# A change to a kernel

A Trainium2 kernel in raw Bass. Each change is traced through the code before it is run; then its result is given, and at the end why.

## The inputs

From the reference program:

~~~python
kernel_name = 'mk_lm_tower_d2_tok_ids256_r4_93718d'
~~~

The reference program's inputs, by name, type and shape:

~~~text
x: int32 [32, 512]
L0_tok_freq_bands: float32 [32]
L0_tok_w1: float32 [64, 128]
L0_tok_b1: float32 [128]
L0_tok_gamma: float32 [128]
L0_tok_beta: float32 [128]
L0_tok_w2: float32 [128, 64]
L0_tok_b2: float32 [64]
L0_attn_w_qkv: float32 [64, 192]
L0_attn_b_qkv: float32 [192]
L0_attn_w_proj: float32 [64, 64]
L0_attn_b_proj: float32 [64]
L0_ffn_router_w: float32 [8, 64]
L0_ffn_w1: float32 [8, 64, 64]
L0_ffn_b1: float32 [8, 64]
L0_ffn_w2: float32 [8, 64, 64]
L0_ffn_b2: float32 [8, 64]
L1_attn_Wqkv: float32 [64, 192]
L1_attn_bqkv: float32 [192]
L1_ffn_Wr: float32 [64, 8]
L1_ffn_br: float32 [8]
L1_ffn_W1: float32 [8, 64, 64]
L1_ffn_b1: float32 [8, 64]
L1_ffn_g1: float32 [8, 64]
L1_ffn_be1: float32 [8, 64]
L1_ffn_m1: float32 [8, 64]
L1_ffn_v1: float32 [8, 64]
L1_ffn_W2: float32 [8, 64, 64]
L1_ffn_b2: float32 [8, 64]
L1_ffn_g2: float32 [8, 64]
L1_ffn_be2: float32 [8, 64]
L1_ffn_m2: float32 [8, 64]
L1_ffn_v2: float32 [8, 64]
L1_ffn_Wo: float32 [8, 64, 64]
L1_ffn_bo: float32 [8, 64]
~~~

## The kernel

This version passes the check below. Parts that the changes do not touch are left out, as marked.

~~~python
from contextlib import ExitStack
import numpy as np
import concourse.bass as bass
from concourse import mybir
F32 = mybir.dt.float32
F32R = mybir.dt.float32r
BF16 = mybir.dt.bfloat16
I32 = mybir.dt.int32
ALU = mybir.AluOpType
ACT = mybir.ActivationFunctionType
AX = mybir.AxisListType.X
NB, T, D = 32, 512, 64
NP = NB // 2
HID = 2 * D
NF = D // 2
NE = 8
EP = NE // 2
NH, DH = 8, 8
HL = NH // 2
ROUTES = 32
KW, DIL = 31, 2
TG = T // DIL
QT = 32
NT = TG // QT
WIN = 64
LN_EPS = 1e-5
BN_EPS = 1e-3
NEG = -1.0e30
# ... lines 29 to 35 stand in the diff
_at = 0
for _name, _n in CONST_PARTS:
    CONST_AT[_name] = (_at, _n)
    _at += _n
CONST_COLS = _at
FIRST_CONST = CONST_AT["center"][0]
def constants():
    c = {}
# ... lines 44 to 50 stand in the diff
    c["dft"] = dft.reshape(4, 128, 2 * NF).transpose(1, 0, 2).reshape(128, -1)
    step = np.float32(2.0 * np.pi / T)
    shift = (step * np.arange(T, dtype=np.float32)[None, :]) * np.arange(NF, dtype=np.float32)[:, None]
    shift = shift.astype(np.float64)
    c["shift"] = np.concatenate([np.cos(shift), np.sin(shift)] * 2, 0)
    k, q = np.arange(128)[:, None], np.arange(128)[None, :]
    c["decay"] = np.where(q >= k, np.power(float(np.float32(ALPHA)), np.maximum(q - k, 0)), 0.0) / np.sqrt(D)
    c["chunk_q"] = np.broadcast_to(np.power(float(np.float32(ALPHA)), q + 1) / np.sqrt(D), (128, 128))
    c["chunk_k"] = np.power(float(np.float32(ALPHA)), 127 - k)
    mask = np.full((4, QT, WIN), NEG)
    for kind, tile in enumerate((0, 1, 2, NT - 1)):
        for r in range(QT):
            first = min(max(tile * QT + r - KW // 2, 0), TG - KW) - window_start(tile)
            mask[kind, r, first:first + KW] = 0.0
    c["winmask"] = np.tile(mask.transpose(1, 0, 2).reshape(QT, -1), (4, 1))
    c["headmask"] = np.kron(np.ones((4, 1)), np.kron(np.eye(HL), np.ones((DH, 1))))
    v = np.zeros((128, 18))
    v[:WIN, 0:8] = v[WIN:2 * WIN, 8:16] = 1.0
    v[:WIN, 16] = v[WIN:2 * WIN, 17] = 1.0
    c["vmask"] = v
    c["rank"] = np.broadcast_to(np.arange(NE, 0, -1), (128, NE))
    pick = np.zeros((4, ROUTES, EP, 128))
    for e in range(NE):
        pick[:, [e, NE + e], e // 2, (e % 2) * 64:(e % 2) * 64 + 64] = 1.0
    c["pick"] = pick.reshape(128, -1)
    parts = np.zeros((4, ROUTES, 2))
    parts[:, 0:2 * NE, 0] = parts[:, 2 * NE:3 * NE, 1] = 1.0
    c["moe_b2"] = parts.reshape(128, 2)
    return np.ascontiguousarray(np.concatenate([c[n] for n, _ in CONST_PARTS], 1).astype(np.float32))
class Buffers:
    pass
def allocate(nc, ctx):
    s = Buffers()
    def sb(name, shape, dt=F32):
        return ctx.enter_context(nc.sbuf_tensor(name, shape, dt))
    s.const = sb("const", [128, CONST_COLS])
    s.h = sb("h", [128, NP, T])
    s.z = sb("z", [128, NB, T])
    s.pick = sb("pick_r", [128, EP, 128], F32R)
    s.winmask = sb("winmask_b", [128, 4, HL, WIN], BF16)
    s.ident_b = sb("ident_b", [128, 128], BF16)
    s.shift = sb("shift_r", [128, T], F32R)
    s.w1s = sb("tok_w1s", [128, HID])
    s.phase = sb("tok_phase", [128, NB])
    s.tok_bias = sb("tok_bias", [128, NB])
    s.tok_w2 = sb("tok_w2", [128, D])
    s.a0_wqk = sb("a0_wqk", [128, 2, 128])
# ... lines 98 to 112 left out
    s.f1_w = s.z[:, NP:NP + EP, :]
    s.f1_r = s.z[:, NP + EP, :]
    s.feat = sb("feat", [128, T])
    s.bn_diag = s.feat[:].rearrange("p (e n) -> p e n", e=EP)
    s.raw = sb("raw", [128, 128 + EP * D + 3 * (NE + EP)])
    at = 0
    def part(*shape):
        nonlocal at
        n = int(np.prod(shape))
# ... lines 122 to 126 left out
    s.loaded = ctx.enter_context(nc.semaphore("loaded"))
    s.bn_ready = ctx.enter_context(nc.semaphore("bn_ready"))
    s.eps = sb("eps", [128, 1])
# ... lines 130 to 141 left out
def const(s, name, rows=128):
    at, n = CONST_AT[name]
    return s.const[0:rows, at:at + n]
# ... lines 145 to 150 left out
def later_loads(s, a):
    experts = lambda t, e: t.rearrange("p (e d) -> p e d", e=e)
    loads = []
    for e2 in range(2):
        n = 64 * e2
        hf = slice(n, n + 64)
# ... lines 157 to 187 left out
def prepare(nc, s, a):
    with ExitStack() as ctx:
        def sb(name, shape, dt=F32):
            return ctx.enter_context(nc.sbuf_tensor(name, shape, dt))
        def sem(name):
            return ctx.enter_context(nc.semaphore(name))
        x_in = sb("x_in", [NB, T], I32)
        signal = sb("signal", [NB, T])
        signal_t = sb("signal_t", [128, 4, NB])
        spec = sb("spec", [NB, 2, NF])
        spec_sq = sb("spec_sq", [NB, 2, NF])
        power = sb("power", [NB, NF])
        is_zero = sb("is_zero", [NB, NF])
        mag = sb("mag", [NB, NF])
        inv = sb("inv", [NB, NF])
        sincos = sb("sincos", [NB, 4, NF])
        mag_t = sb("mag_t", [NF + 1, NB])
        w1m = sb("w1m", [NF + 1, HID])
        rowsum = sb("rowsum", [128, 2])
        ps = [ctx.enter_context(nc.psum_tensor(f"prep_ps{n}", [128, 512], F32)) for n in range(5)]
# ... lines 208 to 210 left out
        block = ctx.enter_context(nc.Block())
        w1 = a["L0_tok_w1"]
        SIGNAL, SIGNAL_T, POWER, SINCOS, MAG_T = 1, 11, 17, 22, 24
        w1_loads = [(w1m[0:NF, :], w1[0:NF, :]), (w1m[NF:NF + 1, :], a["L0_tok_b1"].rearrange("(p n) -> p n", p=1))]
        w1_loads += [(s.w1s[32 * n:32 * n + 32, :], w1[NF:D, :]) for n in range(4)]
        w1_loads += [(s.cols[0:NF, COLS["freq"]:COLS["freq"] + 1], column(a["L0_tok_freq_bands"]))]
# ... lines 217 to 231 left out
        def _(sc):
            sc.dma_start(s.const[:, 0:FIRST_CONST], a["const"][:, 0:FIRST_CONST]).then_inc(const_loaded, 16)
# ... lines 234 to 242 left out
        def _(te):
            te.wait_ge(const_loaded, 16)
            te.wait_ge(dve, SIGNAL)
            for c in range(4):
                nc.tensor.transpose(ps[0][:, c * NB:(c + 1) * NB], signal[:, c * 128:(c + 1) * 128],
                                    const(s, "ident", NB)[:, 0:NB]).then_inc(pe, 1)
            te.wait_ge(dve, SIGNAL_T)
            dft = const(s, "dft").rearrange("p (c n) -> p c n", c=4)
# ... lines 251 to 254 left out
            nc.tensor.transpose(ps[2][:, 0:NB], sincos[:].rearrange("p a b -> p (a b)"),
                                const(s, "ident", NB)[:, 0:NB]).then_inc(pe, 1)
            nc.tensor.transpose(ps[3][0:NF, 0:NB], mag[:], const(s, "ident", NB)[:, 0:NB]).then_inc(pe, 1)
            te.wait_ge(dve, MAG_T)
            nc.tensor.matmul(ps[4][:, 0:NB], w1m[:], mag_t[:], start=True, stop=True).then_inc(pe, 1)
# ... lines 260 to 293 left out
            step(v.tensor_copy(s.shift[:], const(s, "shift")))
# ... lines 295 to 307 left out
            step(v.tensor_tensor(s.shift[up, :], const(s, "shift")[up, :], s.shift[up, :].bitcast(F32), ALU.subtract))
# ... lines 309 to 336 left out
    step(p.tensor_copy(s.ident_b[:], const(s, "ident")))
# ... lines 338 to 347 left out
def done(n):
    return n + (1 + CREDITS)
def give_credits(eng, *semaphores):
    for sem in semaphores:
        eng.sem_inc(sem, CREDITS)
def row(t, n):
    return t[:, bass.ds(n, 1), :].rearrange("p a b -> p (a b)")
class Step:
# ... lines 356 to 359 left out
    def of(self, size):
        return self.turn * (self.unroll // size) + self.offset // size
def staggered(eng, count, unroll, *stages):
    most = max(lead for lead, _ in stages)
    for n in range(-most, 0):
        for lead, stage in stages:
            if n + lead >= 0:
                stage(Step(0, n + lead, unroll))
    last = max(1, -(-most // unroll))
    turns = count // unroll - last
    with eng.Fori(0, turns) as turn:
        for k in range(unroll):
            for lead, stage in stages:
                stage(Step(turn, k + lead, unroll))
    for k in range(last * unroll):
        for lead, stage in stages:
            if k + lead < last * unroll:
                stage(Step(turns, k + lead, unroll))
def unrolled(count, unroll, *stages):
    most = max(lead for lead, _ in stages)
    for n in range(-most, count):
        for lead, stage in stages:
            if 0 <= n + lead < count:
                stage(Step((n + lead) // unroll, (n + lead) % unroll, unroll))
def pool_copy(nc, s, out, in_):
    ones = s.one[:] if len(in_.shape) == 2 else s.one[:].unsqueeze(2)
    return nc.gpsimd.tensor_tensor(out, in_, ones.broadcast_to(in_.shape), ALU.mult)
def spectral_norm(nc, s, a):
    with ExitStack() as ctx:
        def sb(name, shape, dt=F32):
            return [ctx.enter_context(nc.sbuf_tensor(f"sn_{name}{k}", shape, dt)) for k in range(4)]
        def ps(name):
            return [ctx.enter_context(nc.psum_tensor(f"sn_{name}{k}", [128, T], F32)) for k in range(4)]
        def sem(name):
            return ctx.enter_context(nc.semaphore("sn_" + name))
        loads = later_loads(s, a)
        wh, wl = sb("wh", [128, HID], F32R), sb("wl", [128, HID], F32R)
        sq, ln, rstd = sb("sq", [128, T]), sb("ln", [128, T]), sb("rstd", [128, T])
        hid, var = ps("hid"), ps("var")
        s_wh, s_wl, s_hid, s_sq, s_var, s_ln, s_rstd, s_z = [sem(x) for x in ("wh", "wl", "hid", "sq", "var", "ln", "rstd", "z")]
        block = ctx.enter_context(nc.Block())
        @block.gpsimd
        def _(pool):
            give_credits(pool, s_wh)
            def weights(at):
# ... lines 405 to 408 left out
                nc.gpsimd.tensor_tensor(wh[k][:], s.w1s[:], phase.broadcast_to([128, HID]), ALU.mult).then_inc(s_wh, 1)
            staggered(nc.gpsimd, NB, 4, (0, weights))
# ... lines 411 to 418 left out
        def _(te):
            give_credits(te, s_hid, s_var)
            def hidden(at):
                n, k = at.n, at.k
                te.wait_ge(s_wl, done(n))
                te.wait_ge(s_z, done(n - 4))
                nc.tensor.matmul(hid[k][:], wh[k][:], s.shift[:], start=True, stop=False)
                nc.tensor.matmul(hid[k][:], wl[k][:], s.shift[:], start=False, stop=True).then_inc(s_hid, 1)
            def variance(at):
                n, k = at.n, at.k
                te.wait_ge(s_sq, done(n))
                te.wait_ge(s_ln, done(n - 4))
                nc.tensor.matmul(var[k][:], const(s, "mean128"), sq[k][:], start=True, stop=True).then_inc(s_var, 1)
            staggered(nc.tensor, NB, 4, (2, variance), (4, hidden))
        @block.scalar
        def _(sc):
            sc.preload_act_table_set("natural_log_exp_and_others")
            give_credits(sc, s_sq, s_ln, s_rstd)
            def squares(at):
                n, k = at.n, at.k
                sc.wait_ge(s_hid, done(n))
                sc.wait_ge(s_var, done(n - 4))
                nc.scalar.activation(sq[k][:], hid[k][:], ACT.Square, bias=s.tok_bias[:, bass.ds(n, 1)]).then_inc(s_sq, 1)
            def logarithm(at):
                n, k = at.n, at.k
                sc.wait_ge(s_var, done(n))
                sc.wait_ge(s_rstd, done(n - 4))
                nc.scalar.activation(ln[k][:], var[k][:], ACT.Ln, bias=s.eps[:]).then_inc(s_ln, 1)
            def root(at):
                n, k = at.n, at.k
                sc.wait_ge(s_ln, done(n))
                sc.wait_ge(s_z, done(n - 4))
                nc.scalar.activation(rstd[k][:], ln[k][:], ACT.Exp, scale=-0.5).then_inc(s_rstd, 1)
            staggered(nc.scalar, NB, 4, (0, root), (1, logarithm), (3, squares))
            sc.wait_ge(s.bn_ready, 2)
            nc.scalar.activation(s.bn_scale, s.bn_var, ACT.Ln).then_inc(s.bn_ready, 1)
            sc.wait_ge(s.bn_ready, 3)
            nc.scalar.activation(s.bn_scale, s.bn_scale, ACT.Exp, scale=-0.5).then_inc(s.bn_ready, 1)
        @block.vector
        def _(ve):
            give_credits(ve, s_z, s_wl)
            def low(at):
# ... lines 461 to 463 left out
                nc.vector.scalar_tensor_tensor(out=wl[k][:], in0=s.w1s[:], scalar=s.phase[:, bass.ds(n, 1)], in1=wh[k][:].bitcast(F32),
                                               op0=ALU.mult, op1=ALU.subtract).then_inc(s_wl, 1)
            def normalise(at):
                n, k = at.n, at.k
                ve.wait_ge(s_rstd, done(n))
                nc.vector.scalar_tensor_tensor(out=row(s.z, n), in0=hid[k][:], scalar=s.tok_bias[:, bass.ds(n, 1)],
                                               in1=rstd[k][:], op0=ALU.add, op1=ALU.mult).then_inc(s_z, 1)
            staggered(nc.vector, NB, 4, (4, low), (0, normalise))
def tokenizer_output(nc, s):
    with ExitStack() as ctx:
        g = [ctx.enter_context(nc.sbuf_tensor(f"to_g{k}", [128, 2, T], F32)) for k in range(4)]
        y = [ctx.enter_context(nc.psum_tensor(f"to_y{k}", [128, T], F32)) for k in range(4)]
        p_scale, p_bias = [ctx.enter_context(nc.psum_tensor("to_" + x, [128, 512], F32)) for x in ("scale", "bias")]
        s_g, s_y, s_h, s_derived, s_last, s_scaled = [ctx.enter_context(nc.semaphore("to_" + x)) for x in ("g", "y", "h", "derived", "last", "scaled")]
        block = ctx.enter_context(nc.Block())
        @block.scalar
        def _(sc):
            give_credits(sc, s_g)
            def gelu(at):
                sc.wait_ge(s_y, done(at.n - 4))
                nc.scalar.activation(g[at.k][:], s.z[:, bass.ds(at.n * 2, 2), :], ACT.Gelu, scale=col(s, "gamma"),
                                     bias=col(s, "beta")).then_inc(s_g, 1)
            staggered(nc.scalar, NP, 4, (0, gelu))
        @block.gpsimd
        def _(pool):
            n = [0]
            def step(ins):
                ins.then_inc(s_derived, 1)
                n[0] += 1
                pool.wait_ge(s_derived, n[0])
            derive_weights(nc, s, step)
        @block.tensor
        def _(te):
            give_credits(te, s_y)
            def product(at):
                te.wait_ge(s_g, done(at.n))
                te.wait_ge(s_h, done(at.n - 4))
                nc.tensor.matmul(y[at.k][0:64, :], s.tok_w2[:], g[at.k][:, 0, :], start=True, stop=True)
                nc.tensor.matmul(y[at.k][64:128, :], s.tok_w2[:], g[at.k][:, 1, :], start=True, stop=True).then_inc(s_y, 1)
            staggered(nc.tensor, NP, 4, (0, product))
            nc.tensor.matmul(p_bias[:, 0:1], s.a0_wp[:], col(s, "a0_bv"), start=True, stop=True).then_inc(s_last, 1)
            te.wait_ge(s_derived, BN_DIAG)
            nc.tensor.matmul(p_scale[:], const(s, "mean128"), s.feat[:], start=True, stop=True).then_inc(s_last, 1)
        @block.vector
        def _(ve):
            give_credits(ve, s_h)
            def bias(at):
                ve.wait_ge(s_y, done(at.n))
                nc.vector.tensor_scalar(row(s.h, at.n), y[at.k][:], col(s, "tok_b2"), None, ALU.add).then_inc(s_h, 1)
            staggered(nc.vector, NP, 4, (0, bias))
            ve.wait_ge(s_last, 1)
            nc.vector.tensor_tensor(col(s, "a0_bp"), p_bias[:, 0:1], col(s, "a0_bp"), ALU.add)
            ve.wait_ge(s_last, 2)
            w2 = s.f1_w2[:].rearrange("p a b -> p (a b)")
            nc.vector.scalar_tensor_tensor(out=w2, in0=p_scale[:], scalar=float(HID), in1=w2, op0=ALU.mult, op1=ALU.mult)
            nc.vector.memset(s.feat[:], 0.0).then_inc(s_scaled, 1)
            ve.wait_ge(s_scaled, 1)
def window_buffers(nc, ctx):
# ... lines 522 to 569 stand in the diff
                for t in windows:
                    nc.gpsimd.memset(t[:], 0.0).then_inc(s_feat, 1)
                pool.wait_ge(s_feat, 2)
                for t in windows:
                    sums = t[:, :, :, :, 16:18].rearrange("p a b c d -> p (a b c) d")
                    nc.gpsimd.tensor_tensor(sums, sums, const(s, "vmask")[:, 16:18].unsqueeze(1).broadcast_to([128, 2 * NT * NH, 2]), ALU.add)\
                        .then_inc(s_feat, 1)
                pool.wait_ge(s_feat, 4)
            if features:
                give_credits(pool, s_feat)
                def add(at):
                    pool.wait_ge(s_z, done(at.n))
                    pool.wait_ge(s_feat, done(at.n - 1))
                    nc.gpsimd.tensor_tensor(s.feat[:], s.feat[:], row(s.z, at.n), ALU.add).then_inc(s_feat, 1)
                staggered(nc.gpsimd, NP, 4, (0, add))
def neighbourhood_attention(nc, s, v):
    with ExitStack() as ctx:
        def sb(name, shape, dt=F32, n=2):
            return [ctx.enter_context(nc.sbuf_tensor(f"na_{name}{k}", shape, dt)) for k in range(n)]
        def ps(name, shape, n=1):
            return [ctx.enter_context(nc.psum_tensor(f"na_{name}{k}", shape, F32)) for k in range(n)]
        def sem(name):
            return ctx.enter_context(nc.semaphore("na_" + name))
        TURNS = 2 * NP
        GROUPS = 2 * 2 * HL
        kblk = [s.z[:, NP + HL * k:NP + HL * k + HL, :].rearrange("p h (two t) -> p h two t", two=2) for k in range(2)]
        q, kk = sb("q", [128, 2, TG]), sb("k", [128, 2, TG])
        e, et, rowmax = sb("e", [128, GROUPS, WIN]), sb("et", [128, GROUPS // 2, 128]), sb("rowmax", [128, GROUPS])
        rden = sb("rden", [128, GROUPS, 2], n=1)[0]
        on, ot = sb("on", [128, 2, 2, 2, D]), sb("ot", [128, 2, TG])
        p_s = ps("ps", [128, 2, 2, HL * WIN], 2)
        p_t, p_o, p_m = ps("pt", [128, GROUPS // 2, 128])[0], ps("po", [128, 512])[0], ps("pm", [128, 512])[0]
        s_q, s_qd, s_k, s_kd, s_blk, s_v, s_vd, s_score, s_max, s_diff, s_e, s_et, s_etd, s_o, s_rden, s_on, s_ot, s_otd, s_out, s_h = [
            sem(x) for x in ("q", "qd", "k", "kd", "blk", "v", "vd", "score", "max", "diff", "e", "et", "etd", "o", "rden", "on", "ot", "otd", "out", "h")]
        block = ctx.enter_context(nc.Block())
        @block.gpsimd
        def _(pool):
            give_credits(pool, s_blk)
            def keys_by_head(at):
                if at.k == 0:
                    j = at.of(2)
                    pool.wait_ge(s_kd, done(j))
                    pool.wait_ge(s_score, done(2 * j - 3))
                    for h in range(HL):
                        ins = nc.gpsimd.tensor_tensor(kblk[j % 2][:, h, :, :], kk[j % 2][:],
                                                      const(s, "headmask")[:, h:h + 1].unsqueeze(2).broadcast_to([128, 2, TG]), ALU.mult)
                    ins.then_inc(s_blk, 1)
            unrolled(TURNS, 2, (0, keys_by_head))
        @block.tensor
        def _(te):
            give_credits(te, s_q, s_k, s_v, s_score, s_et, s_o, s_ot, s_out)
            def keys(at):
                if at.k == 0:
                    j = at.of(2)
                    te.wait_ge(s_vd, done(2 * j - 2))
                    te.wait_ge(s_otd, done(j - 3))
                    nc.tensor.matmul(p_m[:], s.a0_wqk[:, 1, :], row(s.z, j), start=True, stop=True).then_inc(s_k, 1)
            def queries(at):
                if at.k == 1:
                    j = at.of(2)
                    te.wait_ge(s_kd, done(j))
                    te.wait_ge(s_h, done(j - 3))
                    nc.tensor.matmul(p_m[:], s.a0_wqk[:, 0, :], row(s.z, j), start=True, stop=True).then_inc(s_q, 1)
# ... lines 633 to 638 left out
            def window_values(at):
                j, par = at.of(2), at.k
# ... lines 641 to 644 left out
                else:
                    te.wait_ge(s_qd, done(min(j + 1, NP - 1)))
                    te.wait_ge(s_h, done(j - 2))
                by_head = s.a0_wv[:].rearrange("p (x c d) -> p c x d", c=2, d=DH)
                for t in range(NT):
                    first = par + DIL * window_start(t)
                    window = row(s.z, j)[:, first:first + DIL * (WIN - 1) + 1:DIL]
                    for c in range(2):
                        mm = nc.tensor.matmul(p_m[WIN * c:WIN * c + WIN, 64 * t:64 * t + 64], window, by_head[:, c],
                                              start=True, stop=True, skip_group_check=True)
                mm.then_inc(s_v, 1)
            def turn(at):
                if at.k == 1:
                    j = at.of(2)
# ... lines 659 to 661 left out
                    for par in range(2):
                        for half in range(2):
                            mm = nc.tensor.transpose(p_m[:, par * TG + half * 128:par * TG + half * 128 + 128],
                                                     on[j % 2][:, par, half, :, :].rearrange("p b d -> p (b d)"), const(s, "ident"))
                    mm.then_inc(s_ot, 1)
            def project(at):
                if at.k == 1:
                    j = at.of(2)
                    te.wait_ge(s_otd, done(j))
                    te.wait_ge(s_kd, done(min(j + 3, NP - 1)))
                    te.wait_ge(s_vd, done(min(2 * j + 4, TURNS - 1)))
                    nc.tensor.matmul(p_m[:], s.a0_wp[:], ot[j % 2][:].rearrange("p a b -> p (a b)"), start=True, stop=True).then_inc(s_out, 1)
            def scores(at):
                j, par = at.of(2), at.k
# ... lines 676 to 680 left out
                for _, c, b, f in tiles[:16]:
                    r = slice(32 * (2 * b + f), 32 * (2 * b + f) + 32)
                    kind = (0, 1, 1, 2)[c]
                    nc.tensor.matmul(p_s[b][QT * c:QT * c + QT, f, :, :], s.ident_b[r, r], s.winmask[r, kind:kind + 2, :, :],
                                     start=True, stop=False, skip_group_check=True)
                for half, c, b, f in tiles:
                    r = slice(32 * (2 * b + f), 32 * (2 * b + f) + 32)
                    t = 4 * half + c
                    w = window_start(t)
                    mm = nc.tensor.matmul(p_s[b][QT * c:QT * c + QT, f, half, :], q[j % 2][r, par, t * QT:t * QT + QT],
                                          kblk[j % 2][r, :, par, w:w + WIN], start=False, stop=True, skip_group_check=True)
                mm.then_inc(s_score, 1)
            def transposes(b):
                def stage(at):
                    te.wait_ge(s_e, done(2 * at.n + b))
                    te.wait_ge(s_etd, done(2 * at.n + b - 1))
                    for c in range(GROUPS // 2):
                        mm = nc.tensor.transpose(p_t[:, c, :], e[b][:, 2 * c:2 * c + 2, :].rearrange("p h w -> p (h w)"), const(s, "ident"))
                    mm.then_inc(s_et, 1)
                return stage
            def values(b):
                def stage(at):
                    j, par = at.of(2), at.k
# ... lines 704 to 707 left out
                    for f in range(2):
                        for half in range(2):
                            for c2 in range(2):
                                hp = 2 * f + c2
                                at_col = ((half * 2 + b) * HL + hp) * 18
                                for t in range(4):
                                    mm = nc.tensor.matmul(p_o[QT * t:QT * t + QT, at_col:at_col + 18],
                                                          et[b][:, (f * 2 + half) * 2 + c2, QT * t:QT * t + QT],
                                                          v[j % 2][:, par * NT + 4 * half + t, b, hp, :], start=True, stop=True, skip_group_check=True)
                    mm.then_inc(s_o, 1)
                return stage
            unrolled(TURNS, 2, (3, scores), (3, even_values), (5, queries),
# ... lines 720 to 722 left out
        def _(sc):
            sc.preload_act_table_set("natural_log_exp_and_others")
            give_credits(sc, s_qd, s_kd, s_vd, s_e, s_etd, s_otd)
            def fetch_queries(at):
                if at.k == 1:
                    j = at.of(2)
                    sc.wait_ge(s_q, done(j))
                    sc.wait_ge(s_score, done(2 * j - 3))
                    nc.scalar.activation(q[j % 2][:], p_m[:].rearrange("p (t two) -> p two t", two=2), ACT.Identity, bias=col(s, "a0_bq")).then_inc(s_qd, 1)
            def fetch_keys(at):
                if at.k == 0:
                    j = at.of(2)
                    sc.wait_ge(s_k, done(j))
                    sc.wait_ge(s_blk, done(j - 2))
                    nc.scalar.activation(kk[j % 2][:], p_m[:].rearrange("p (t two) -> p two t", two=2), ACT.Identity, bias=col(s, "a0_bk")).then_inc(s_kd, 1)
# ... lines 738 to 752 left out
            def exponential(b):
                def stage(at):
                    sc.wait_ge(s_diff, done(2 * at.n + b))
                    nc.scalar.activation(e[b][:], e[b][:], ACT.Exp, scale=float(DH) ** -0.5).then_inc(s_e, 1)
# ... lines 757 to 772 left out
        def _(ve):
# ... lines 774 to 783 left out
            def normalise(at):
# ... lines 785 to 790 left out
                nc.vector.tensor_tensor(on[j % 2][:, par].rearrange("p a b (h c d) -> p (a b h) c d", c=2, d=DH),
                                        o[:, :, 0:16].rearrange("p g (c d) -> p g c d", c=2),
                                        rden[:].unsqueeze(3).broadcast_to([128, GROUPS, 2, DH]), ALU.mult).then_inc(s_on, 1)
# ... lines 794 to 801 left out
def mixture_of_experts(nc, s):
    with ExitStack() as ctx:
        def sb(name, shape, dt=F32, n=2):
            return [ctx.enter_context(nc.sbuf_tensor(f"me_{name}{k}", shape, dt)) for k in range(n)]
        def ps(name, shape, n=1):
            return [ctx.enter_context(nc.psum_tensor(f"me_{name}{k}", shape, F32)) for k in range(n)]
        PAIRS = 4
# ... lines 809 to 818 left out
        s_rl, s_lt, s_rt, s_route, s_gap, s_tanh, s_ctin = [ctx.enter_context(nc.semaphore("me_" + x)) for x in (
            "rl", "lt", "rt", "route", "gap", "tanh", "s_ctin")]
        LINKS = 20
        s_zero, s_hz, s_t, s_ct, s_w1, s_c, s_g, s_gw, s_w2, s_h = [
            ctx.enter_context(nc.semaphore("me_" + x)) for x in ("zero", "hz", "t", "ct", "w1", "c", "g", "gw", "w2", "h")]
        block = ctx.enter_context(nc.Block())
# ... lines 825 to 828 left out
        def _(pool):
            nc.gpsimd.memset(ct_in[:], 0.0).then_inc(s_zero, 1)
            give_credits(pool, s_hz)
            def tokens(at):
                nc.gpsimd.tensor_tensor(row(s.h, at.n), row(s.h, at.n), row(s.z, at.n), ALU.add).then_inc(s_hz, 1)
            unrolled(NP, 2, (0, tokens))
        @block.tensor
        def _(te):
            give_credits(te, s_t, s_w1, s_c, s_w2, s_rl, s_rt)
            def logits_of(at):
                c = at.of(16)
                if at.k == 0:
                    te.wait_ge(s_route, LINKS * c + (LINKS * (CREDITS - 1) + 1))
                    for j in range(PAIRS):
                        mm = nc.tensor.matmul(p_r[32 * j:32 * j + 32, :], s.moe_wr[:, 0:32], row(s.z, PAIRS * c + j), start=True, stop=True, skip_group_check=True)
                    mm.then_inc(s_rl, 1)
                if at.k == 1:
                    te.wait_ge(s_lt, done(c))
                    for tile in range(4):
                        mm = nc.tensor.transpose(p_r[:, tile * 128:tile * 128 + 128], logits_t[:, tile * 128:tile * 128 + 128], const(s, "ident"))
                    mm.then_inc(s_rt, 1)
            def turn(at):
                if at.k % 8 == 0:
                    two, part = at.of(8), at.k // 8
                    te.wait_ge(s_ctin, done(at.of(16)))
                    te.wait_ge(s_ct, done(two - 1))
                    for c in range(4):
                        mm = nc.tensor.transpose(p_t[:, c * 128:c * 128 + 128], ct_in[:, c, 2 * part:2 * part + 2, :, :].rearrange("p j b n -> p (j b n)"),
                                                 const(s, "ident"))
                    mm.then_inc(s_t, 1)
            def first(at):
                slot, ep = where(at)
                te.wait_ge(s_g, done(at.n - 1))
                for b in range(2):
                    for e2 in range(2):
                        mm = nc.tensor.matmul(p_1[half[e2], b, :], s.moe_w1[half[b], 2 * ep + e2, :], row(s.z, at.of(4))[half[b], :],
                                              start=True, stop=True, skip_group_check=True)
                mm.then_inc(s_w1, 1)
            def spread(at):
                slot, ep = where(at)
                routes = ct[at.of(8) % 2]
                if at.k % 8 == 0:
                    te.wait_ge(s_ct, done(at.of(8)))
                te.wait_ge(s_gw, done(at.n - 1))
                for b in range(2):
                    rows = slice((2 * slot + b) * ROUTES, (2 * slot + b + 1) * ROUTES)
                    mm = nc.tensor.matmul(p_c[:, b, :], s.pick[rows, ep, :], routes[rows, :], start=True, stop=True, skip_group_check=True)
                mm.then_inc(s_c, 1)
                if ep == 0:
                    te.wait_ge(s_h, done(at.of(4) - 2))
                    nc.tensor.matmul(p_y[slot][:], s.moe_b2[half[slot], :], routes[half[slot], :], start=True, stop=False, skip_group_check=True)
            def second(at):
                slot, ep = where(at)
                te.wait_ge(s_gw, done(at.n))
                for b in range(2):
                    mm = nc.tensor.matmul(p_y[slot][half[b], :], s.moe_w2[:, ep, :], gw[at.k % 2][:, b, :], start=False, stop=(ep == EP - 1),
                                          skip_group_check=True)
                mm.then_inc(s_w2, 1)
            unrolled(EP * NP, 16, (2, first), (1, spread), (0, second), (4, turn), (18, logits_of))
        @block.scalar
        def _(sc):
            give_credits(sc, s_ct, s_g, s_lt, s_tanh)
            def router(at):
# ... lines 892 to 896 left out
                if at.k == 5:
                    sc.wait_ge(s_gap, done(c))
                    nc.scalar.activation(gap[:], gap[:], ACT.Tanh, scale=0.5).then_inc(s_tanh, 1)
            def gelu(at):
# ... lines 901 to 903 left out
                nc.scalar.activation(g[at.k % 2][:], p_1[:], ACT.Gelu, bias=col(s, "moe_b1", ep)).then_inc(s_g, 1)
            def fetch(at):
                if at.k % 8 == 0:
                    sc.wait_ge(s_t, done(at.of(8)))
                    sc.wait_ge(s_c, done(at.n - 9))
                    nc.scalar.activation(ct[at.of(8) % 2][:], p_t[:], ACT.Copy).then_inc(s_ct, 1)
            unrolled(EP * NP, 16, (2, gelu), (4, fetch), (18, router))
        @block.vector
        def _(ve):
# ... lines 913 to 916 left out
            def wide(x):
# ... lines 918 to 980 left out
            def weigh(at):
# ... lines 982 to 984 left out
                nc.vector.tensor_tensor(gw[at.k % 2][:], p_c[:], g[at.k % 2][:], ALU.mult).then_inc(s_gw, 1)
            def residual(at):
                slot, ep = where(at)
                if ep == EP - 1:
# ... lines 989 to 991 left out
                    nc.vector.tensor_tensor(row(s.h, i), p_y[slot][:], row(s.h, i), ALU.add).then_inc(s_h, 1)
            unrolled(EP * NP, 16, (1, weigh), (0, residual), (18, router))
CHUNK = 128
CHUNKS = T // CHUNK
def decayed_attention(nc, s):
    with ExitStack() as ctx:
        def sb(name, shape, n=2):
            return [ctx.enter_context(nc.sbuf_tensor(f"da_{name}{k}", shape, F32)) for k in range(n)]
        def ps(name, shape):
            return ctx.enter_context(nc.psum_tensor("da_" + name, shape, F32))
# ... lines 1002 to 1007 left out
        s_zero, s_qk, s_qkd, s_v, s_vd, s_qd, s_s, s_sm, s_w, s_st, s_state, s_y, s_h, *s_zin = [
            ctx.enter_context(nc.semaphore("da_" + x)) for x in ("zero", "qk", "qkd", "v", "vd", "s_qd", "s", "s_sm", "w", "st", "state", "y", "h", "zin0", "zin1")]
        block = ctx.enter_context(nc.Block())
# ... lines 1011 to 1022 left out
        def _(pool):
            nc.gpsimd.memset(state[:], 0.0).then_inc(s_zero, 1)
            give_credits(pool, s_qd)
            def decayed_queries(at):
                pool.wait_ge(s_qkd, done(at.n))
                pool.wait_ge(s_y, done(at.n - 2))
                nc.gpsimd.tensor_tensor(qd[at.k][:].rearrange("p (c n) -> p c n", c=CHUNKS - 1),
                                        q[at.k][:, CHUNK:].rearrange("p (c n) -> p c n", c=CHUNKS - 1),
                                        const(s, "chunk_q").unsqueeze(1).broadcast_to([128, CHUNKS - 1, CHUNK]), ALU.mult).then_inc(s_qd, 1)
            unrolled(NP, 2, (0, decayed_queries))
        @block.tensor
        def _(te):
            give_credits(te, s_qk, s_v, s_s, s_w, s_y)
            def project(at):
                k = at.k
                te.wait_ge(s_zin[k], at.of(2) * 32 + 32)
                te.wait_ge(s_qkd, done(at.n - 1))
                for x in range(2):
                    for b in range(2):
                        z = row(s.z, at.n) if b == x else swapped[k][:]
                        mm = nc.tensor.matmul(p_qk[half[b], x, :], s.a1_wqk[half[x], :], z[half[x], :], start=True, stop=True, skip_group_check=True)
                mm.then_inc(s_qk, 1)
                te.wait_ge(s_vd, done(at.n - 1))
                for c in range(CHUNKS):
                    for b in range(2):
                        mm = nc.tensor.matmul(p_v[:, b, chunk(c)], row(s.z, at.n)[half[b], chunk(c)], s.a1_wvk[half[b], :, :].rearrange("p a b -> p (a b)"),
                                              start=True, stop=True, skip_group_check=True)
                mm.then_inc(s_v, 1)
            def scores(at):
# ... lines 1052 to 1054 left out
                for c in range(CHUNKS):
                    for b in range(2):
                        mm = nc.tensor.matmul(p_s[:, b, chunk(c)], kk[k][half[b], chunk(c)], q[k][half[b], chunk(c)], start=True, stop=True, skip_group_check=True)
                mm.then_inc(s_s, 1)
                te.wait_ge(s_vd, done(at.n))
                te.wait_ge(s_st, done(at.n - 1))
                for j in range(CHUNKS - 1):
                    for b in range(2):
                        mm = nc.tensor.matmul(p_w[half[b], D * j:D * j + D], kd[k][:, b, j, :], v[k][:, b, j, :], start=True, stop=True, skip_group_check=True)
                mm.then_inc(s_w, 1)
            def outputs(at):
# ... lines 1066 to 1073 left out
                for c in range(1, CHUNKS):
                    mm = nc.tensor.matmul(p_y[:, chunk(c)], state[:, c - 1, :], qd[k][:, chunk(c - 1)], start=False, stop=(c == CHUNKS - 1), skip_group_check=True)
                mm.then_inc(s_y, 1)
            unrolled(NP, 2, (0, scores), (1, project), (0, outputs))
        @block.scalar
        def _(sc):
            give_credits(sc, s_qkd)
            def fetch(at):
# ... lines 1082 to 1086 left out
                nc.scalar.activation(kk[k][:], p_qk[:, 1, :], ACT.Identity, bias=col(s, "a1_bk")).then_inc(s_qkd, 1)
            unrolled(NP, 2, (0, fetch))
        @block.vector
        def _(ve):
            give_credits(ve, s_vd, s_sm, s_st, s_h)
            ve.sem_inc(s_state, 2 * CREDITS)
            def values(at):
# ... lines 1094 to 1097 left out
                bias = [s.a1_bvk[:, m, :].unsqueeze(1).broadcast_to([128, 2 * CHUNKS, D]) for m in range(2)]
                nc.vector.tensor_tensor(v[k][:].rearrange("p b c d -> p (b c) d"), fetched[:, 0], bias[0], ALU.add)
                nc.vector.scalar_tensor_tensor(out=kd[k][:].rearrange("p b c d -> p (b c) d"), in0=fetched[:, 1], scalar=const(s, "chunk_k"), in1=bias[1],
                                               op0=ALU.mult, op1=ALU.add).then_inc(s_vd, 1)
            def decay(at):
# ... lines 1103 to 1105 left out
                nc.vector.tensor_tensor(sm[k][:].rearrange("p b c n -> p (b c) n"), p_s[:].rearrange("p b (c n) -> p (b c) n", c=CHUNKS),
                                        const(s, "decay").unsqueeze(1).broadcast_to([128, 2 * CHUNKS, CHUNK]), ALU.mult).then_inc(s_sm, 1)
# ... lines 1108 to 1119 left out
            def residual(at):
                ve.wait_ge(s_y, done(at.n))
                nc.vector.tensor_tensor(row(s.h, at.n), p_y[:], row(s.h, at.n), ALU.add).then_inc(s_h, 1)
            ve.wait_ge(s_zero, 1)
            unrolled(NP, 2, (0, decay), (0, states), (1, values), (0, residual))
def soft_router(nc, s):
    with ExitStack() as ctx:
        def sb(name, shape):
            return ctx.enter_context(nc.sbuf_tensor("sr_" + name, shape, F32))
        logits, w = sb("logits", [128, 4, NE]), sb("w", [128, 4, NE])
        top, total = sb("top", [128, 4]), sb("total", [128, 4])
        wide_w = sb("wide", [128, 4, NE, D])
        ps = [ctx.enter_context(nc.psum_tensor(f"sr_p{k}", [128, 4, 128], F32)) for k in range(6)]
        s_p, s_v, s_a = [ctx.enter_context(nc.semaphore("sr_" + x)) for x in ("pe", "dve", "act")]
        block = ctx.enter_context(nc.Block())
        @block.tensor
        def _(te):
            for c in range(4):
                nc.tensor.matmul(ps[0][:, c, :], s.feat[:, c * 128:c * 128 + 128], s.f1_wr[:], start=True, stop=True).then_inc(s_p, 1)
# ... lines 1139 to 1141 left out
                    nc.tensor.matmul(ps[1 + ep][:, c, :], wide_w[:, c, 2 * ep:2 * ep + 2, :].rearrange("p a b -> p (a b)"), const(s, "ident"),
                                     start=True, stop=True).then_inc(s_p, 1)
# ... lines 1144 to 1148 left out
        def _(sc):
            sc.preload_act_table_set("natural_log_exp_and_others")
            sc.wait_ge(s_v, 4)
            nc.scalar.activation(w[:], logits[:], ACT.Exp).then_inc(s_a, 1)
            for ep in range(EP):
                sc.wait_ge(s_p, 4 + 4 * (ep + 1))
                nc.scalar.activation(s.f1_w[:, ep, :], ps[1 + ep][:].rearrange("p a b -> p (a b)"), ACT.Copy).then_inc(s_a, 1)
            sc.wait_ge(s_p, 24)
            nc.scalar.activation(s.f1_r, ps[5][:].rearrange("p a b -> p (a b)"), ACT.Copy).then_inc(s_a, 1)
        @block.vector
        def _(ve):
# ... lines 1160 to 1164 left out
            def wide(t):
# ... lines 1166 to 1177 left out
def soft_experts(nc, s, out):
    with ExitStack() as ctx:
        def sb(name, shape, n=2):
            return [ctx.enter_context(nc.sbuf_tensor(f"se_{name}{k}", shape, F32)) for k in range(n)]
        def ps(name, shape, n=1):
            return [ctx.enter_context(nc.psum_tensor(f"se_{name}{k}", shape, F32)) for k in range(n)]
# ... lines 1184 to 1187 left out
        s_hr, s_w1, s_a1, s_w2, s_a2, s_wo, s_res, s_t, s_rows, *s_zin = [
            ctx.enter_context(nc.semaphore("se_" + x)) for x in ("hr", "w1", "s_a1", "w2", "s_a2", "wo", "s_res", "t", "s_rows", "zin0", "zin1")]
        s_out = [ctx.enter_context(nc.semaphore(f"se_out{k}")) for k in range(2)]
        block = ctx.enter_context(nc.Block())
# ... lines 1192 to 1195 left out
        def _(pool):
            give_credits(pool, s_hr)
            def shift(at):
                nc.gpsimd.tensor_tensor(row(s.h, at.n), row(s.h, at.n), s.f1_r, ALU.add).then_inc(s_hr, 1)
            unrolled(NP, 2, (0, shift))
        @block.tensor
        def _(te):
            give_credits(te, s_w1, s_w2, s_wo, s_t)
            def first(at):
                slot, ep = where(at)
                if ep == 0:
                    te.wait_ge(s_zin[slot], at.of(8) * 32 + 32)
                te.wait_ge(s_a1, done(at.n - 2))
                for e2 in range(2):
                    for b in range(2):
                        z = row(s.z, at.of(4)) if b == e2 else swapped[slot]
                        mm = nc.tensor.matmul(p_1[at.k % 2][half[b], e2, :], s.f1_w1[half[e2], 2 * ep + e2, :], z[half[e2], :],
                                              start=True, stop=True, skip_group_check=True)
                mm.then_inc(s_w1, 1)
            def second(at):
# ... lines 1216 to 1218 left out
                for b in range(2):
                    for e2 in range(2):
                        mm = nc.tensor.matmul(p_2[half[e2], b, :], s.f1_w2[half[b], 2 * ep + e2, :], a1[at.k % 2][half[b], e2, :],
                                              start=True, stop=True, skip_group_check=True)
                mm.then_inc(s_w2, 1)
            def third(at):
                _, ep = where(at)
                te.wait_ge(s_a2, done(at.n))
                if ep == 0:
                    te.wait_ge(s_res, done(at.of(4) - 1))
                for b in range(2):
                    mm = nc.tensor.matmul(p_y[half[b], :], s.f1_wo[:, ep, :], a2[at.k % 2][:, b, :], start=(ep == 0), stop=(ep == EP - 1),
                                          skip_group_check=True)
                mm.then_inc(s_wo, 1)
            def turn(at):
                slot, ep = where(at)
                if ep == EP - 1:
# ... lines 1236 to 1238 left out
                    for c in range(4):
                        mm = nc.tensor.transpose(p_t[:, c * 128:c * 128 + 128], res[slot][:, c::4], const(s, "ident"))
                    mm.then_inc(s_t, 1)
            unrolled(EP * NP, 8, (3, first), (2, second), (1, third), (0, turn))
        @block.scalar
        def _(sc):
            give_credits(sc, s_a1, s_rows)
            def relu(at):
# ... lines 1247 to 1249 left out
                for e2 in range(2):
                    ins = nc.scalar.activation(a1[at.k % 2][:, e2, :], p_1[at.k % 2][:, e2, :], ACT.Relu,
                                               scale=col(s, "f1_g1", 2 * ep + e2), bias=col(s, "f1_be1", 2 * ep + e2))
                ins.then_inc(s_a1, 1)
            def fetch(at):
                slot, ep = where(at)
                if ep == EP - 1:
                    sc.wait_ge(s_t, done(at.of(4)))
                    sc.wait_ge(s_out[slot], at.of(8) * 16 + 16)
# ... lines 1259 to 1262 left out
        def _(ve):
            give_credits(ve, s_a2, s_res)
            def weigh(at):
# ... lines 1266 to 1268 left out
                nc.vector.scalar_tensor_tensor(out=a2[at.k % 2][:], in0=p_2[:], scalar=col(s, "f1_be2", ep),
                                               in1=s.f1_w[:, ep, :].unsqueeze(1).broadcast_to([128, 2, T]),
                                               op0=ALU.max, op1=ALU.mult).then_inc(s_a2, 1)
            def residual(at):
                slot, ep = where(at)
                if ep == EP - 1:
# ... lines 1275 to 1278 left out
                    nc.vector.tensor_tensor(res[slot][:], p_y[:], row(s.h, i), ALU.add).then_inc(s_res, 1)
            unrolled(EP * NP, 8, (1, weigh), (0, residual))
        @block.sync
        def _(sp):
# ... lines 1283 to 1294 left out
            for x in s_out:
                sp.wait_ge(x, 16 * (1 + NP // 2))
# ... lines 1297 to 1331 left out
~~~

## The check

Each version is built for the chip and then run in the instruction-level simulator with its race detector on. The run must end, and the outputs must be finite and agree with the reference within bounds. A version can fail by a data race, a semaphore race, a deadlock, NaN or inf, wrong values, a read of memory that it has not written, or a refusal by the build. The simulator fills memory that was never written with NaN and refuses most reads of bytes that still belong to an earlier tile.

## Change 1, to the kernel above

~~~diff
--- before.py
+++ after.py
@@ -29,7 +29,7 @@
 ALPHA = 0.99
 def window_start(t):
     return min(max(t * QT - KW // 2, 0), TG - WIN)
-CONST_PARTS = [("ident", 128), ("dft", 4 * 2 * NF), ("shift", T), ("center", 128), ("mean64", 128), ("mean128", 128),
+CONST_PARTS = [("ident", 128), ("dft", 4 * 2 * NF), ("shift", T), ("center", 128), ("mean64", 32), ("select", 128), ("mean128", 128),
                ("decay", 128), ("chunk_q", 128), ("chunk_k", 1), ("winmask", 4 * WIN), ("headmask", HL), ("vmask", 18), ("rank", NE),
                ("pick", EP * 128), ("moe_b2", 2)]
 CONST_AT = {}
@@ -44,7 +44,8 @@
     c["ident"] = np.eye(128)
     block = np.kron(np.eye(2), np.full((D, D), 1.0 / D))
     c["center"] = np.eye(128) - block
-    c["mean64"] = block
+    c["mean64"] = np.kron(np.eye(2, 32), np.full((D, 1), 1.0 / D))
+    c["select"] = np.tile(np.kron(np.eye(32, 2), np.ones((1, D))), (4, 1))
     c["mean128"] = np.full((128, 128), 1.0 / HID)
     t = np.arange(T)[:, None] * np.arange(NF)[None, :] % T * (2 * np.pi / T)
     dft = np.concatenate([np.cos(t), -np.sin(t)], 1)
@@ -522,48 +523,68 @@
     return [ctx.enter_context(nc.sbuf_tensor(f"na_v{k}", [128, 2 * NT, 2, HL, 18], F32)) for k in range(2)]
 def layer_norm(nc, s, tag, features=False, windows=None):
     with ExitStack() as ctx:
-        def sb(name):
-            return [ctx.enter_context(nc.sbuf_tensor(f"{tag}_{name}{k}", [128, T], F32)) for k in range(4)]
-        sq, ln, rstd = sb("sq"), sb("ln"), sb("rstd")
-        cen, var = [[ctx.enter_context(nc.psum_tensor(f"{tag}_{x}{k}", [128, T], F32)) for k in range(4)] for x in ("cen", "var")]
-        s_cen, s_sq, s_var, s_ln, s_rstd, s_z, s_feat = [ctx.enter_context(nc.semaphore(f"{tag}_s_{x}"))
-                                                         for x in ("cen", "sq", "var", "ln", "rstd", "z", "feat")]
+        def sb(name, n):
+            return [ctx.enter_context(nc.sbuf_tensor(f"{tag}_{name}{k}", [128, T], F32)) for k in range(n)]
+        def ps(name, n):
+            return [ctx.enter_context(nc.psum_tensor(f"{tag}_{name}{k}", [128, T], F32)) for k in range(n)]
+        sq, rstd = sb("sq", 8), sb("rstd", 2)
+        cen, var, wide = ps("cen", 3), ps("var", 1)[0], ps("wide", 4)
+        s_cen, s_sq, s_moved, s_var, s_ln, s_rstd, s_wide, s_z, s_feat = [ctx.enter_context(nc.semaphore(f"{tag}_s_{x}"))
+                                                                         for x in ("cen", "sq", "moved", "var", "ln", "rstd", "wide", "z", "feat")]
         block = ctx.enter_context(nc.Block())
         @block.tensor
         def _(te):
-            give_credits(te, s_cen, s_var)
+            give_credits(te, s_cen, s_var, s_wide)
             def centre(at):
-                te.wait_ge(s_z, done(at.n - 4))
-                nc.tensor.matmul(cen[at.k][:], const(s, "center"), row(s.h, at.n), start=True, stop=True).then_inc(s_cen, 1)
+                te.wait_ge(s_sq, done(at.n - 3))
+                te.wait_ge(s_moved, done(at.n - 3))
+                nc.tensor.matmul(cen[at.n % 3][:], const(s, "center"), row(s.h, at.n), start=True, stop=True).then_inc(s_cen, 1)
             def variance(at):
-                te.wait_ge(s_sq, done(at.n))
-                te.wait_ge(s_ln, done(at.n - 4))
-                nc.tensor.matmul(var[at.k][:], const(s, "mean64"), sq[at.k][:], start=True, stop=True).then_inc(s_var, 1)
-            staggered(nc.tensor, NP, 4, (2, variance), (4, centre))
+                if at.k == 3:
+                    te.wait_ge(s_sq, done(at.n))
+                    te.wait_ge(s_ln, done(at.of(4) - 1))
+                    for j in range(4):
+                        mm = nc.tensor.matmul(var[32 * j:32 * j + 32, :], const(s, "mean64"), sq[(at.n - 3 + j) % 8][:], start=True, stop=True,
+                                              skip_group_check=True)
+                    mm.then_inc(s_var, 1)
+            def spread(at):
+                if at.k == 3:
+                    q = at.of(4)
+                    te.wait_ge(s_rstd, done(q))
+                    te.wait_ge(s_z, done(4 * q - 1))
+                    for j in range(4):
+                        r = slice(32 * j, 32 * j + 32)
+                        mm = nc.tensor.matmul(wide[j][:], const(s, "select")[r, :], rstd[q % 2][r, :], start=True, stop=True, skip_group_check=True)
+                    mm.then_inc(s_wide, 1)
+            unrolled(NP, 4, (7, centre), (4, variance), (0, spread))
         @block.scalar
         def _(sc):
             sc.preload_act_table_set("natural_log_exp_and_others")
             give_credits(sc, s_sq, s_ln, s_rstd)
             def squares(at):
                 sc.wait_ge(s_cen, done(at.n))
-                sc.wait_ge(s_var, done(at.n - 4))
-                nc.scalar.activation(sq[at.k][:], cen[at.k][:], ACT.Square).then_inc(s_sq, 1)
-            def logarithm(at):
-                sc.wait_ge(s_var, done(at.n))
-                sc.wait_ge(s_rstd, done(at.n - 4))
-                nc.scalar.activation(ln[at.k][:], var[at.k][:], ACT.Ln, bias=s.eps[:]).then_inc(s_ln, 1)
-            def root(at):
-                sc.wait_ge(s_ln, done(at.n))
-                sc.wait_ge(s_z, done(at.n - 4))
-                nc.scalar.activation(rstd[at.k][:], ln[at.k][:], ACT.Exp, scale=-0.5).then_inc(s_rstd, 1)
-            staggered(nc.scalar, NP, 4, (0, root), (1, logarithm), (3, squares))
+                sc.wait_ge(s_var, done((at.n - 8) // 4))
+                nc.scalar.activation(sq[at.n % 8][:], cen[at.n % 3][:], ACT.Square).then_inc(s_sq, 1)
+            def deviations(at):
+                if at.k == 3:
+                    q = at.of(4)
+                    sc.wait_ge(s_var, done(q))
+                    sc.wait_ge(s_wide, done(q - 2))
+                    nc.scalar.activation(rstd[q % 2][:], var[:], ACT.Ln, bias=s.eps[:]).then_inc(s_ln, 1)
+                    sc.wait_ge(s_ln, done(q))
+                    nc.scalar.activation(rstd[q % 2][:], rstd[q % 2][:], ACT.Exp, scale=-0.5).then_inc(s_rstd, 1)
+            unrolled(NP, 4, (5, squares), (2, deviations))
         @block.vector
         def _(ve):
-            give_credits(ve, s_z)
+            give_credits(ve, s_moved, s_z)
+            def move(at):
+                ve.wait_ge(s_cen, done(at.n))
+                nc.vector.tensor_copy(row(s.z, at.n), cen[at.n % 3][:]).then_inc(s_moved, 1)
             def normalise(at):
-                ve.wait_ge(s_rstd, done(at.n))
-                nc.vector.tensor_tensor(row(s.z, at.n), cen[at.k][:], rstd[at.k][:], ALU.mult).then_inc(s_z, 1)
-            staggered(nc.vector, NP, 4, (0, normalise))
+                ve.wait_ge(s_wide, done(at.of(4)))
+                ve.wait_ge(s_moved, done(at.n))
+                nc.vector.tensor_tensor(row(s.z, at.n), wide[at.k][:], row(s.z, at.n), ALU.mult).then_inc(s_z, 1)
+            unrolled(NP, 4, (6, move), (0, normalise))
         @block.gpsimd
         def _(pool):
             if windows:
~~~

### Trace

**Step 1. The hunks, in order.**
- `CONST_PARTS`: `mean64` shrinks from 128 to 32 columns and a 128-column `select` is added before `mean128`. `CONST_COLS` grows by 32, and later offsets move.
- `constants()`: new values for `mean64` and `select`.
- `layer_norm` buffers: `sq` 8, `rstd` 2, no `ln`; PSUM `cen` 3, `var` 1, `wide` 4. New semaphores are `s_moved` and `s_wide`.
- Tensor block: `centre` uses `cen[n % 3]`, `variance` runs once per four rows, and `spread` is new. `unrolled` leads are 7, 4, 0.
- Scalar block: `squares` uses `sq[n % 8]`, `deviations` runs once per four. Leads are 5, 2.
- Vector block: new `move` copies `cen` to `s.z`; `normalise` multiplies `wide` by `s.z`. Leads are 6, 0.

**Step 2. Constants.** `np.kron(np.eye(2, 32), np.full((64, 1), 1/64))` has shape 128x32: column 0 averages partitions 0-63, column 1 averages 64-127, the rest are zero. `np.kron(np.eye(32, 2), np.ones((1, 64)))` is 32x128, tiled to 128x128. Both widths agree with `CONST_PARTS`. `FIRST_CONST` is still 128 + 256 + 512 = 896, and lookups go by name through `CONST_AT`. The uploads of the later columns are in left-out lines. Nothing wrong appears here.

**Step 3. Space and operands.** PSUM holds 3 + 1 + 4 = 8 tensors of 512 fp32, one bank each, so eight banks. SBUF in this phase falls from 12 to 10 rows of 2 KiB; `const` grows by 128 bytes per partition. Variance output is `var[32 * j:32 * j + 32, :]`, 32 columns of weight into one quadrant each, so the four `start=True` matmuls clear separate bank x quadrant regions, as the Trainium skill's PSUM page describes. `spread` takes row strips starting at 0, 32, 64, 96 and writes a different bank `wide[j]` for each, so differing row tiles do not share a bank. Legal.

**Step 4. Do the unused variance rows give NaN?** Rows 2-31 of each quadrant are zero, written by the matmul. `ACT.Ln` with `bias=s.eps[:]` gives the log of a positive number, and the exponential is finite. `select` multiplies those rows by 0. No NaN.

**Step 5. Slot reuse on the scalar side.** `squares(8)` overwrites `sq[0]`, last read by variance group 0, and waits `s_var` at `done((8 - 8) // 4)` = `done(0)`. `squares(11)` also waits `done(0)`, and `squares(12)` waits `done(1)`. The single `var` bank is rewritten for group q after `s_ln` at `done(q - 1)`. `rstd[q % 2]` is rewritten after `s_wide` at `done(q - 2)`, and the in-place exponential waits `s_ln` at `done(q)`. These close.

**Step 6. Two engines read `cen` together.** `squares(n)` and `move(n)` both wait `s_cen` at `done(n)`, then both read `cen[n % 3]`. No wait orders them. The Trainium skill's PSUM page says ScalarE and VectorE reads of one bank x quadrant collide, reads against reads included, when they overlap in time. The old code had the scalar read finish before `normalise` read, through `s_rstd`. Whether the simulator reports two reads is not shown by the code; it stays a possible fault that depends on timing.

**Step 7. Queue orders, by hand.** `unrolled` runs n from -most to 15 and calls each stage at n + lead.

Tensor:
- n = -7 to -4: centre 0, 1, 2, 3.
- n = -3, -2, -1: centre 4, 5, 6; at n = -1 also variance group 0 (`at.n` = 3).
- n = 0, 1, 2: centre 7, 8, 9.
- n = 3: centre 10, then variance group 1 (`at.n` = 7), then spread q = 0 (`at.n` = 3, `at.k` = 3).

Scalar: squares 0 to 6, then deviations q = 0 at n = 1, then squares 7 onward.

Vector: n = -6 to -1: move 0 to 5. n = 0: move 6, then normalise 0. n = 1: move 7, then normalise 1.

**Step 8. Does the ring of three `cen` slots let the tensor queue reach spread 0?** `centre` quotes `te.wait_ge(s_moved, done(at.n - 3))`.
- centre 7 needs move 4, centre 8 needs move 5, centre 9 needs move 6. All of these precede normalise 0 on the vector queue, and `cen` 4, 5, 6 are computed by then. These pass.
- centre 10 needs `done(7)` = 8 + CREDITS, so moves 0 to 7 must have finished.

The vector queue after move 6 meets normalise 0, with `ve.wait_ge(s_wide, done(at.of(4)))` = `done(0)` = 1 + CREDITS. The tensor block gave CREDITS to `s_wide`; the one further increment comes from `mm.then_inc(s_wide, 1)` in spread q = 0. That stands after centre 10 on the tensor queue. Move 7 stands after normalise 0 on the vector queue.

So `s_moved` is at 7 + CREDITS while centre 10 asks for 8 + CREDITS, and `s_wide` is at CREDITS while normalise 0 asks for 1 + CREDITS.

**Step 9. Could any other increment break it?** `s_moved` is raised only by `move` and by the vector block's credits; `s_wide` only by `spread` and the tensor block's credits. CREDITS cancels on both sides, so its left-out value does not matter. Each engine's waits are taken in program order on its own queue, and the stage list inside one n puts `centre` first, before `spread`. The scalar queue does not help: squares 7 needs only centre 7, deviations q = 0 needs only variance group 0, and both can finish without changing either semaphore. The cycle is centre 10 -> move 7 -> normalise 0 -> spread 0 -> centre 10. It closes on every schedule.

**Step 10. Remaining places.** Pool's `add` waits `s_z` and would simply starve; the `windows` part does not touch the cycle. `spread` q = 1 waits `s_z` at `done(3)`, which protects `wide` from being overwritten, but it is never reached. The layout of `Step` lines 356-359 is left out; `of` and the calls in `unrolled` show turn and offset, and n and k follow from their use as row number and offset.

**Step 11. Weighing.** The constants, bank counts, operands and scalar-side slots hold. Two faults remain. The unordered pair of reads of `cen` by the scalar and vector engines is possible and depends on timing and on whether two reads are reported. The wait cycle among centre 10, move 7, normalise 0 and spread 0 is certain, in the first call of `layer_norm`, since the vector lead of 6 lets only moves 0 to 6 run before normalise 0. The forecast is a deadlock: the run stops with tensor waiting on `s_moved` and vector waiting on `s_wide`.

Verdict before the run: it deadlocks (chance of passing: 4 in 100).

### Result

The version failed with a data race.

~~~text
PsumBankConflict: PSUM bank conflict (core 0): Activation READ(ln0_cen0) and the earlier DVE READ(ln0_cen0) both use PSUM bank 0, partitions 0-31, and nothing orders them: the earlier instruction is DVE instruction #110 and engine Activation is only synchronized with DVE instructions through #109.
Prior Instruction I-1178 : DVE TensorCopy wait:S[ln0_s_cen]>=17 out=[dt.float32@z_set:[[16384, 128], [1, 512]]] in=[dt.float32@ln0_cen0_set:[[512, 128], [1, 512]]]  update:S[ln0_s_moved]++1
Current Instruction I-1107 : ACT Activation wait:S[ln0_s_var]>=15 out=[dt.float32@ln0_sq0_set:[[512, 128], [1, 512]]] in=[dt.float32@ln0_cen0_set:[[512, 128], [1, 512]], 0, 1, 0] func=ActivationFunctionType.Square  update:S[ln0_s_sq]++1
~~~

## Trying a fix

Step 6 found it: I-1178 is `move(0)` (`ln0_s_cen` >= 17, `done(0)`), I-1107 is `squares(0)` (`ln0_s_var` >= 15, `done(-2)`), and nothing orders their reads of `ln0_cen0`. `squares` must await `s_moved`. Steps 8 and 9 hold too, so `move` needs lead 7.

~~~diff
--- before.py
+++ after.py
@@ -564,4 +564,5 @@
             def squares(at):
                 sc.wait_ge(s_cen, done(at.n))
+                sc.wait_ge(s_moved, done(at.n))
                 sc.wait_ge(s_var, done((at.n - 8) // 4))
                 nc.scalar.activation(sq[at.n % 8][:], cen[at.n % 3][:], ACT.Square).then_inc(s_sq, 1)
@@ -585,5 +586,5 @@
                 ve.wait_ge(s_moved, done(at.n))
                 nc.vector.tensor_tensor(row(s.z, at.n), wide[at.k][:], row(s.z, at.n), ALU.mult).then_inc(s_z, 1)
-            unrolled(NP, 4, (6, move), (0, normalise))
+            unrolled(NP, 4, (7, move), (0, normalise))
         @block.gpsimd
         def _(pool):
~~~

Each scalar read of `cen` now follows the vector read of that row. With lead 7, `move(4q + 7)` stands before `normalise(4q)`, so `centre(4q + 10)` and variance group q + 1, both ahead of spread q, can finish. `deviations` q needs moves only through 4q + 6. No buffer grows. The new wait could close a cycle, but the traced queues show none; left-out constant uploads remain the main risk. Chance of passing: 90 in 100.

The patched version passed the check.

The run bears out ordering the pair; it does not prove the lead of 7, which was not tested alone, and the patched version was not run on a chip. The patch cures the fault, giving up the overlap of the two reads of one row. "`squares` must await `s_moved`" is too strong: `move` waiting for `s_sq` at `done(at.n)` would order them too. `centre`'s own `s_moved` wait is now implied by its `s_sq` wait.

## Why change 1 failed

The deciding rule, shown by the message and stated by the Trainium skill's PSUM page, is that two engines need ordering on a bank and quadrant even for two reads. In the kernel before the change `normalise` waited for `s_rstd`, which follows `squares` through the `s_sq`, `s_var` and `s_ln` waits.

A chip would be exposed too: the PSUM page measured overlapping ScalarE and VectorE reads raising `PSUM_COLLISION` and mostly returning wrong data.

The trace in hindsight. Step 6 found the very pair and stopped at "Whether the simulator reports two reads is not shown by the code". It had just cited the page that counts reads against reads, and the check runs with the race detector on and fails a data race. Step 11 then ranked the pair as "possible", assuming that a missing order needs lucky timing to be reported. It did not place the events: row 0 of `move` and `squares` comes long before centre 10, so the conflict is met first.

The cycle of steps 8 and 9 recounts correctly: centre 10 asks for moves 0 to 7, while normalise 0 stands after move 6 and before move 7. The failing run ended before reaching it, so no run showed it. The patched version lacks it: with a vector lead of 7, move 7 stands before normalise 0, so centre 10 and then spread 0 can be issued.

To carry over. When a change lets two engines access one PSUM bank and quadrant, be it by two reads, look for a wait, direct or through a chain of other waits, that puts one access after the other; a shared producer semaphore alone releases both. When two faults are found, place each at its first row or trip before ranking them.
